# A change to a kernel

A Trainium2 kernel in Tile for eight cores. Each change is traced through the code before it is run; then its result is given, and at the end why.

## The inputs

From the reference program:

~~~python
kernel_name = 'mk_seq_postln_d1_jaxref_r8_e421c1'
~~~

The reference program's inputs, by name, type and shape, before any split over the cores:

~~~text
L0_attn_x: bfloat16 [4, 256, 512]
L0_attn_wq: bfloat16 [512, 512]
L0_attn_wk: bfloat16 [512, 512]
L0_attn_wv: bfloat16 [512, 512]
L0_attn_wo: bfloat16 [512, 512]
L0_ffn_w_gate: bfloat16 [1376, 512]
L0_ffn_w_up: bfloat16 [1376, 512]
L0_ffn_w_down: bfloat16 [512, 1376]
~~~

## The kernel

This version passes the check below.

~~~python
import numpy as np
import ml_dtypes
from concourse import mybir
import concourse.bass as bass
BF = mybir.dt.bfloat16
F32 = mybir.dt.float32
I8 = mybir.dt.int8
ALU = mybir.AluOpType
ACTF = mybir.ActivationFunctionType
AX = mybir.AxisListType
BIG = -30000.0
CUT = 0.5 - 2.0 ** -17
EPS = 1e-5
INTER = 1376
NBLK = 11
BANK = 2048
def input_shard_spec():
    return {"L0_attn_x": (("core_a", "core_b"), None, None)}
def _bits(a):
    return np.ascontiguousarray(a.astype(ml_dtypes.bfloat16)).view(np.float32)
def _tables():
    t = np.arange(256).astype(np.float64)
    cs = np.stack([np.cos(t), np.sin(t)], axis=1)
    eye = np.eye(128)
    row = np.arange(128)
    pm = ((row[:, None] // 16) % 2 == np.arange(2)[None, :]).astype(float)
    one = np.stack([row % 32 == 16, row % 32 == 0], axis=1).astype(float)
    st_f32 = np.concatenate([cs[:128], cs[128:], pm, one], axis=1)
    static = np.concatenate([_bits(np.concatenate([eye, eye[:, :64]], axis=1)),
                             st_f32.astype(np.float32)], axis=1)
    dyn = []
    for h in range(2):
        qa, qb = 64 * h + np.arange(64), 192 - 64 * h + np.arange(64)
        q = np.r_[qb, qa]
        k = np.arange(128)
        diag = np.concatenate([np.where(k[None, :] + 128 <= qb[:, None], 0.0, BIG),
                               np.where(k[None, :] <= qa[:, None], 0.0, BIG)], axis=0)
        dyn.append(np.concatenate([_bits(diag), (0.25 * cs[q]).astype(np.float32)], axis=1))
    return np.ascontiguousarray(static), np.ascontiguousarray(np.concatenate(dyn, axis=0))
def kernel(tc, ins, outs):
    nc = tc.nc
    out = outs[0]
    x = ins["L0_attn_x"]
    st_n, dy_n = _tables()
    st_d = nc.inline_tensor(st_n, name="tabstatic")
    dy_d = nc.inline_tensor(dy_n, name="tabcore")
    MM = nc.tensor.matmul
    ET = mybir.EngineType
    with tc.sbuf_pool(name="sb", bufs=1) as sb, tc.psum_pool(name="ps", bufs=1) as ps, \
            tc.manual_schedule(engines={ET.PE, ET.DVE, ET.Activation, ET.Pool}):
        def bank(b, n=1, name=None, dt=F32):
            return ps.tile([128, n, 512 if dt == F32 else 1024], dt, offset=b * BANK, name=name)
        stf = sb.tile([128, 104], F32, name="stf")
        dyf = sb.tile([128, 66], F32, name="dyf")
        st, dy = stf[:].bitcast(BF), dyf[:].bitcast(BF)
        xq = sb.tile([128, 512], BF, name="xq")
        xT = sb.tile([128, 4, 256], BF, name="xT")
        wkT = [sb.tile([128, 4, 256], BF, name=f"wkT{i}") for i in range(2)]
        wqT = [sb.tile([128, 4, 256], BF, name=f"wqT{i}") for i in range(2)]
        wvT = sb.tile([128, 4, 512], BF, name="wvT")
        woT = sb.tile([128, 4, 512], BF, name="woT")
        wgT = sb.tile([128, 4, INTER], BF, name="wgT")
        wuT = sb.tile([128, 4, INTER], BF, name="wuT")
        wdT = sb.tile([128, NBLK, 512], BF, name="wdT")
        warm = sb.tile([128, 512], BF, name="warm")
        nc.vector.memset(warm[:], 0.0)
        wk, wq = ins["L0_attn_wk"], ins["L0_attn_wq"]
        wd = ins["L0_ffn_w_down"]
        nc.sync.dma_start_transpose(out=xT[:], in_=x[0])
        for i in range(2):
            nc.sync.dma_start_transpose(out=wkT[i][:], in_=wk[256 * i:256 * i + 256, :])
            nc.sync.dma_start_transpose(out=wqT[i][:], in_=wq[256 * i:256 * i + 256, :])
        nc.sync.dma_start_transpose(out=wvT[:], in_=ins["L0_attn_wv"][:, :])
        nc.sync.dma_start_transpose(out=woT[:], in_=ins["L0_attn_wo"][:, :])
        nc.sync.dma_start_transpose(out=wgT[:], in_=ins["L0_ffn_w_gate"][:, :])
        nc.sync.dma_start_transpose(out=wuT[:], in_=ins["L0_ffn_w_up"][:, :])
        nc.sync.dma_start_transpose(out=wdT[:, 0:10, :], in_=wd[:, 0:1280])
        nc.sync.dma_start_transpose(out=wdT[:, 10:11, :], in_=wd[:, INTER - 128:INTER])
        nc.scalar.dma_start(out=stf[:], in_=st_d[:, :])
        half = nc.gpsimd.partition_id() % 2
        nc.gpsimd.dma_start(out=xq[0:64, :], in_=x[0, bass.ds(192 - half * 64, 64), :])
        nc.gpsimd.dma_start(out=xq[64:128, :], in_=x[0, bass.ds(half * 64, 64), :])
        nc.gpsimd.dma_start(out=dyf[:], in_=dy_d[bass.ds(half * 128, 128), :])
        eye, eyeX = st[:, 0:128], st[:, 0:192]
        sf = stf[:, 96:104]
        pmask = [sf[:, 4:5], sf[:, 5:6]]
        onec = [sf[:, 6:7], sf[:, 7:8]]
        diag = dy[:, 0:128]
        qcs = dyf[:, 64:66]
        vS = sb.tile([128, 2, 32, 17], BF, name="vS")
        P = [sb.tile([128, 4, 256], BF, name=f"P{g}") for g in range(8)]
        qm = [sb.tile([128, 256], BF, name=f"qm{t}") for t in range(4)]
        mhalf = sb.tile([128, 1], F32, name="mhalf")
        for t in range(4):
            nc.gpsimd.memset(qm[t][:], 0.0)
        nc.gpsimd.memset(vS[:, :, :, 16:17], 1.0)
        nc.gpsimd.memset(mhalf[:], -0.5)
        wm = bank(0, name="wm")
        for i in range(7):
            MM(wm[:, 0, :], warm[:, 0:128], warm[:], start=True, stop=True)
        S = [bank(2 * s, 2, name=f"S{s}") for s in range(2)]
        for s in range(2):
            nc.vector.memset(S[s][64:128].rearrange("p r (a c) -> p r a c", a=2)[:, :, :, 0:128], BIG)
        xqT = sb.tile([128, 4, 128], BF, name="xqT")
        kr = [[sb.tile([128, 256], BF, name=f"kr{b}{i}") for b in range(2)] for i in range(2)]
        qr = [sb.tile([128, 256], BF, name=f"qr{i}") for i in range(2)]
        kT = [[sb.tile([128, 2, 256], BF, name=f"kT{i}{p}") for p in range(2)] for i in range(2)]
        qS = [[sb.tile([128, 2, 128], BF, name=f"qS{i}{p}") for p in range(2)] for i in range(2)]
        def rope(pk, dst, cos, sin, nm, pool=False):
            ts = sb.tile([128, 256], F32, name=nm + "s")
            nc.scalar.mul(ts[:], pk, sin)
            te = ts[:].rearrange("p (i e) -> p i e", e=2)
            de = dst[:].rearrange("p (i e) -> p i e", e=2)
            if pool:
                tcs = sb.tile([128, 256], F32, name=nm + "c")
                nc.scalar.mul(tcs[:], pk, cos)
                ce = tcs[:].rearrange("p (i e) -> p i e", e=2)
                nc.gpsimd.tensor_tensor(de[:, :, 0], ce[:, :, 0], te[:, :, 1], ALU.subtract)
                nc.gpsimd.tensor_tensor(de[:, :, 1], ce[:, :, 1], te[:, :, 0], ALU.add)
            else:
                pe = pk.rearrange("p (i e) -> p i e", e=2)
                nc.vector.scalar_tensor_tensor(de[:, :, 0], pe[:, :, 0], cos, te[:, :, 1], ALU.mult, ALU.subtract)
                nc.vector.scalar_tensor_tensor(de[:, :, 1], pe[:, :, 1], cos, te[:, :, 0], ALU.mult, ALU.add)
        def kproj(i):
            pk = bank(4, name=f"pk{i}")
            for b in range(2):
                for k in range(4):
                    MM(pk[:, 0, 256 * b:256 * b + 256], xT[:, k, 128 * b:128 * b + 128], wkT[i][:, k, :],
                       start=(b == 0 and k == 0), stop=(k == 3), skip_group_check=True)
            return pk
        def krope(i, pk):
            for b in range(2):
                rope(pk[:, 0, 256 * b:256 * b + 256], kr[i][b], sf[:, 2 * b:2 * b + 1], sf[:, 2 * b + 1:2 * b + 2],
                     f"kt{i}{b}", pool=(i == 1))
        def qproj(i):
            pq = bank(5, name=f"pq{i}")
            for k in range(4):
                MM(pq[:, 0, 0:256], xqT[:, k, :], wqT[i][:, k, :], start=(k == 0), stop=(k == 3))
            return pq
        def qrope(i, pq):
            rope(pq[:, 0, 0:256], qr[i], qcs[:, 0:1], qcs[:, 1:2], f"qt{i}", pool=(i == 1))
        def ktrans(i):
            kp = bank(6, name=f"kp{i}", dt=BF)[:, 0, 0:512]
            for b in range(2):
                for t in range(2):
                    nc.tensor.transpose(kp[:, 256 * t + 128 * b:256 * t + 128 * b + 128],
                                        kr[i][b][:, 128 * t:128 * t + 128], eye)
            for p in range(2):
                dst = kT[i][p][:].rearrange("p a b -> p (a b)")
                if i == 0 and p == 0:
                    nc.vector.tensor_scalar(dst, kp, pmask[p], onec[p], ALU.mult, ALU.add)
                else:
                    nc.scalar.activation(dst, kp, ACTF.Identity, scale=pmask[p], bias=onec[p])
        def qtrans(i):
            qp = bank(7, name=f"qp{i}", dt=BF)[:, 0, 0:256]
            for t in range(2):
                nc.tensor.transpose(qp[:, 128 * t:128 * t + 128], qr[i][:, 128 * t:128 * t + 128], eye)
            for p in range(2):
                dst = qS[i][p][:].rearrange("p a b -> p (a b)")
                if i == 0 and p == 0:
                    nc.vector.tensor_scalar(dst, qp, pmask[p], None, ALU.mult)
                else:
                    nc.scalar.mul(dst, qp, pmask[p])
            for t in range(2):
                for p in range(2):
                    nc.gpsimd.tensor_copy(
                        qm[2 * i + t][:, 128 * p:128 * p + 128].rearrange("q (r c) -> q r c", c=32)[:, :, 16 * p:16 * p + 16],
                        qr[i][:, 128 * t:128 * t + 128].rearrange("q (r c) -> q r c", c=32)[:, :, 16 * p:16 * p + 16])
        def vproj(b):
            pv = bank(6 + b, name=f"pv{b}")[:, 0, :]
            for k in range(4):
                MM(pv, xT[:, k, 128 * b:128 * b + 128], wvT[:, k, :], start=(k == 0), stop=(k == 3))
            nc.scalar.copy(vS[:, b, :, 0:16], pv.rearrange("p (h d) -> p h d", d=16))
        def smask(g):
            s = g % 2
            for rr in range(2):
                for p in range(2):
                    MM(S[s][:, rr, 256 * p + 128:256 * p + 256], eye, diag,
                       start=(p == 0), stop=False, skip_group_check=True)
        def smm(g):
            t, s = g // 2, g % 2
            i, tt = t // 2, t % 2
            for p in range(2):
                for rr in range(2):
                    r = slice(64 * s + 32 * rr, 64 * s + 32 * rr + 32)
                    o = 256 * p
                    MM(S[s][0:64, rr, o:o + 256], qS[i][p][r, tt, 0:64], kT[i][p][r, tt, :],
                       start=False, stop=True, skip_group_check=True)
                    MM(S[s][64:128, rr, o + 128:o + 256], qS[i][p][r, tt, 64:128], kT[i][p][r, tt, 0:128],
                       start=False, stop=True, skip_group_check=True)
        def smax(g):
            t, s = g // 2, g % 2
            dst = qm[t][:, 16:240].rearrange("q (p c) -> q c p", p=2)[:, 64 * s:64 * s + 33:32, :]
            nc.vector.tensor_reduce(dst, S[s][:].rearrange("p r (a c) -> p r a c", a=2),
                                    axis=AX.X, op=ALU.max, negate=True)
        T = {}
        qN = [sb.tile([128, 2, 128], BF, name=f"qN{t}") for t in range(4)]
        def talloc(g):
            T[g] = bank(4 + 2 * (g % 2), 2, name=f"T{g}")
        def qneg(t):
            talloc(2 * t)
            qp = T[2 * t][:, 1, 384:512].bitcast(BF)
            for p in range(2):
                nc.tensor.transpose(qp[:, 128 * p:128 * p + 128], qm[t][:, 128 * p:128 * p + 128], eye)
            nc.scalar.copy(qN[t][:].rearrange("p a b -> p (a b)"), qp)
        def tmask(g):
            for rr in range(2):
                for p in range(2):
                    o = 192 * p
                    MM(T[g][:, rr, o + 64:o + 192], diag, st[:, 64:192], start=(p == 0), stop=False, skip_group_check=True)
        def tmm(g):
            t, s = g // 2, g % 2
            i, tt = t // 2, t % 2
            for p in range(2):
                for rr in range(2):
                    r = slice(64 * s + 32 * rr, 64 * s + 32 * rr + 32)
                    o = 192 * p
                    MM(T[g][:, rr, o:o + 128], kT[i][p][r, tt, 0:128], qN[t][r, p, :],
                       start=False, stop=True, skip_group_check=True)
                    MM(T[g][:, rr, o + 128:o + 192], kT[i][p][r, tt, 128:256], qN[t][r, p, 0:64],
                       start=False, stop=True, skip_group_check=True)
            nc.scalar.activation(P[g][:, :, 0:192].rearrange("p (r a) c -> p r a c", r=2),
                                 T[g][:, :, 0:384].rearrange("p r (a c) -> p r a c", a=2), ACTF.Exp)
        rsum = sb.tile([128, 32], F32, name="rsum")
        an = [sb.tile([128, 128], BF, name=f"an{t}") for t in range(4)]
        aT = [sb.tile([128, 128], BF, name=f"aT{t}") for t in range(4)]
        def pvout(g):
            return T[g][:, 0, 384:452].rearrange("p (h d) -> p h d", d=17)
        def pvmm(g):
            o = pvout(g)
            for j in range(4):
                for b in range(2):
                    MM(o[:, j, :], P[g][:, j, 128 * b:128 * b + 128], vS[:, b, 4 * g + j, :],
                       start=(j == 0 and b == 0), stop=(b == 1), skip_group_check=True)
        def pvmul(g):
            t, s = g // 2, g % 2
            o = pvout(g)
            rs = rsum[:, 4 * g:4 * g + 4]
            nc.vector.reciprocal(rs.unsqueeze(2), o[:, :, 16:17])
            nc.vector.tensor_mul(an[t][:, 64 * s:64 * s + 64].rearrange("p (h d) -> p h d", d=16),
                                 o[:, :, 0:16], rs.unsqueeze(2).broadcast_to([128, 4, 16]))
        pk = kproj(0)
        krope(0, pk)
        xqp = bank(6, name="xqp", dt=BF)[:, 0, 0:512]
        for k in range(4):
            nc.tensor.transpose(xqp[:, 128 * k:128 * k + 128], xq[:, 128 * k:128 * k + 128], eye)
        nc.vector.tensor_copy(xqT[:].rearrange("p a b -> p (a b)"), xqp)
        pq = qproj(0)
        qrope(0, pq)
        ktrans(0)
        qtrans(0)
        for g in range(8):
            nc.gpsimd.memset(P[g][:, :, 192:256], 0.0)
        smask(0)
        smm(0)
        smax(0)
        pk = kproj(1)
        smask(1)
        smm(1)
        smax(1)
        krope(1, pk)
        pq = qproj(1)
        qrope(1, pq)
        ktrans(1)
        qtrans(1)
        vproj(0)
        vproj(1)
        for t in range(4):
            if t < 3:
                smask(2 * t + 2)
                smm(2 * t + 2)
                smax(2 * t + 2)
            if t >= 1:
                pvmul(2 * t - 1)
            qneg(t)
            if t < 3:
                smask(2 * t + 3)
                smm(2 * t + 3)
                smax(2 * t + 3)
            tmask(2 * t)
            tmm(2 * t)
            talloc(2 * t + 1)
            tmask(2 * t + 1)
            tmm(2 * t + 1)
            pvmm(2 * t)
            pvmul(2 * t)
            pvmm(2 * t + 1)
        pvmul(7)
        scr = sb.tile([128, 1], F32, name="scr")
        nc.scalar.activation(scr[:], P[7][:, 3, 191:192], ACTF.Silu)
        po = bank(2, name="po")[:, 0, :]
        MM(po, eye, xq[:], start=True, stop=False)
        for t in range(4):
            ap = bank(t % 2, name=f"ap{t}", dt=BF)[:, 0, 0:128]
            nc.tensor.transpose(ap, an[t][:], eye)
            nc.vector.tensor_copy(aT[t][:], ap)
            MM(po, aT[t][:], woT[:, t, :], start=False, stop=(t == 3))
        def lnstats(ys, nm):
            n = len(ys)
            bs = sb.tile([128, n, 6], F32, name=nm + "st")
            mv = sb.tile([128, 2], F32, name=nm + "mv")
            ve = sb.tile([128, 1], F32, name=nm + "ve")
            rs = sb.tile([128, 1], F32, name=nm + "rs")
            nm_ = sb.tile([128, 1], F32, name=nm + "nm")
            for i, y in enumerate(ys):
                nc.vector.bn_stats(bs[:, i, :], y)
            nc.vector.bn_aggr(mv[:], bs[:])
            nc.gpsimd.tensor_scalar(ve[:], mv[:, 1:2], EPS, None, ALU.add)
            nc.gpsimd.tensor_tensor(rs[:], ve[:], mhalf[:], ALU.pow)
            nc.vector.scalar_tensor_tensor(nm_[:], mv[:, 0:1], -1.0, rs[:], ALU.mult, ALU.mult)
            return mv, rs, nm_
        hb = [sb.tile([128, 256], BF, name=f"hb{i}") for i in range(2)]
        hf = [sb.tile([128, 256], F32, name=f"hf{i}") for i in range(2)]
        hT = [sb.tile([128, 2, 128], BF, name=f"hT{i}") for i in range(2)]
        mv, rs, nmr = lnstats([po], "l1")
        nc.vector.tensor_scalar(hb[0][:], po[:, 0:256], mv[:, 0:1], rs[:], ALU.subtract, ALU.mult)
        nc.scalar.activation(hb[1][:], po[:, 256:512], ACTF.Identity, scale=rs[:], bias=nmr[:])
        for i in range(2):
            hp = bank(i, name=f"hp{i}", dt=BF)[:, 0, 0:256]
            for k in range(2):
                nc.tensor.transpose(hp[:, 128 * k:128 * k + 128], hb[i][:, 128 * k:128 * k + 128], eye)
            if i == 0:
                nc.vector.tensor_copy(hT[i][:].rearrange("p a b -> p (a b)"), hp)
            else:
                nc.scalar.copy(hT[i][:].rearrange("p a b -> p (a b)"), hp)
        for i in range(2):
            nc.vector.tensor_scalar(hf[i][:], po[:, 256 * i:256 * i + 256], mv[:, 0:1], rs[:], ALU.subtract, ALU.mult)
        qb = [sb.tile([128, 4, 128], BF, name=f"qb{i}") for i in range(4)]
        groups = [(0, 4), (4, 8), (8, 10), (10, 11)]
        gub = [(4, 5), (6, 7), (0, 1), (3, 3)]
        for gi, (b0, b1) in enumerate(groups):
            w = 128 * (b1 - b0)
            if gi < 3:
                pg = bank(gub[gi][0], name=f"pg{gi}")[:, 0, 0:w]
                pu = bank(gub[gi][1], name=f"pu{gi}")[:, 0, 0:w]
            else:
                both = bank(3, name="pgu")[:, 0, :]
                pg, pu = both[:, 0:w], both[:, 256:256 + w]
            for ps_, wt in ((pg, wgT), (pu, wuT)):
                for b in range(b0, b1):
                    c0 = 128 * b if b < 10 else INTER - 128
                    sl = slice(128 * (b - b0), 128 * (b - b0) + 128)
                    for k in range(4):
                        MM(ps_[:, sl], wt[:, k, c0:c0 + 128], hT[k // 2][:, k % 2, :], start=(k == 0), stop=(k == 3))
            s = sb.tile([128, 512], F32, name=f"s{gi}")
            v = sb.tile([128, 512], F32, name=f"v{gi}")
            cl = sb.tile([128, 512], F32, name=f"cl{gi}")
            q8 = sb.tile([128, 512], I8, name=f"q8{gi}")
            nc.scalar.activation(s[:, :w], pg, ACTF.Silu, scale=1.0 / 128)
            nc.vector.tensor_mul(v[:, :w], pu, s[:, :w])
            nc.vector.tensor_scalar(cl[:, :w], v[:, :w], CUT, -CUT, ALU.min, ALU.max)
            nc.vector.tensor_sub(q8[:, :w], v[:, :w], cl[:, :w])
            nc.scalar.mul(qb[gi][:, 0:b1 - b0, :].rearrange("p a b -> p (a b)"), q8[:, :w], 128.0)
        nc.gpsimd.memset(qb[3][0:32, 0, :], 0.0)
        pd = [bank(4 + i, name=f"pd{i}")[:, 0, 0:256] for i in range(2)]
        def down(i, blks):
            for b in blks:
                gi = [j for j, (b0, b1) in enumerate(groups) if b0 <= b < b1][0]
                MM(pd[i], qb[gi][:, b - groups[gi][0], :], wdT[:, b, 256 * i:256 * i + 256],
                   start=(b == 0), stop=(b == NBLK - 1))
        down(0, range(10))
        down(1, range(4))
        down(0, [10])
        down(1, range(4, 11))
        c2 = [sb.tile([128, 256], F32, name=f"c2{i}") for i in range(2)]
        q2 = [sb.tile([128, 256], I8, name=f"q2{i}") for i in range(2)]
        y2 = [sb.tile([128, 256], F32, name=f"y2{i}") for i in range(2)]
        ob = sb.tile([128, 512], BF, name="ob")
        for i in range(2):
            nc.vector.tensor_scalar(c2[i][:], pd[i], CUT, -CUT, ALU.min, ALU.max)
            nc.vector.tensor_sub(q2[i][:], pd[i], c2[i][:])
            nc.vector.tensor_add(y2[i][:], hf[i][:], q2[i][:])
        mv2, rs2, nmr2 = lnstats([y2[0][:], y2[1][:]], "l2")
        nc.vector.tensor_scalar(ob[:, 0:256], y2[0][:], mv2[:, 0:1], rs2[:], ALU.subtract, ALU.mult)
        nc.scalar.activation(ob[:, 256:512], y2[1][:], ACTF.Identity, scale=rs2[:], bias=nmr2[:])
        every = sb.tile([128, 8, 512], BF, name="every")
        with tc.collective(replica_groups=[list(range(8))], shared_outs=[every[:]], sems=1) as cc:
            (recv,) = cc.sems
            cc.remote_dma_broadcast_einops(every[:], ob[:], remote_sem=recv, repeat="R p f -> S p R f")
            cc.wait_inc(recv, 16, acquire=[every[:]])
        ev = every[:].rearrange("p (b h) c -> p h b c", h=2)
        od = out.rearrange("b (q p) c -> q p b c", p=64)
        for h in range(2):
            nc.sync.dma_start(out=od[3 - h], in_=ev[0:64, h])
            nc.scalar.dma_start(out=od[h], in_=ev[64:128, h])
~~~

## The check

Each version is built for the chip and then run in the instruction-level simulator with its race detector on. The run must end, and the outputs must be finite and agree with the reference within bounds. A version can fail by a data race, a semaphore race, a deadlock, NaN or inf, wrong values, a read of memory that it has not written, or a refusal by the build. The simulator fills memory that was never written with NaN and refuses most reads of bytes that still belong to an earlier tile. Tile gives a tile its slot at its first write; tiles of one tag take their slots in the order in which the code first writes them, while other ready work may be reordered; a deadlock over slots is found when the kernel is built.

## Change 1, to the kernel above

~~~diff
--- before.py
+++ after.py
@@ -63,7 +63,6 @@
         wuT = sb.tile([128, 4, INTER], BF, name="wuT")
         wdT = sb.tile([128, NBLK, 512], BF, name="wdT")
         warm = sb.tile([128, 512], BF, name="warm")
-        nc.vector.memset(warm[:], 0.0)
         wk, wq = ins["L0_attn_wk"], ins["L0_attn_wq"]
         wd = ins["L0_ffn_w_down"]
         nc.sync.dma_start_transpose(out=xT[:], in_=x[0])
@@ -91,7 +90,8 @@
         P = [sb.tile([128, 4, 256], BF, name=f"P{g}") for g in range(8)]
         qm = [sb.tile([128, 256], BF, name=f"qm{t}") for t in range(4)]
         mhalf = sb.tile([128, 1], F32, name="mhalf")
-        for t in range(4):
+        nc.vector.memset(warm[:], 0.0)
+        for t in range(2):
             nc.gpsimd.memset(qm[t][:], 0.0)
         nc.gpsimd.memset(vS[:, :, :, 16:17], 1.0)
         nc.gpsimd.memset(mhalf[:], -0.5)
@@ -104,70 +104,58 @@
         xqT = sb.tile([128, 4, 128], BF, name="xqT")
         kr = [[sb.tile([128, 256], BF, name=f"kr{b}{i}") for b in range(2)] for i in range(2)]
         qr = [sb.tile([128, 256], BF, name=f"qr{i}") for i in range(2)]
-        kT = [[sb.tile([128, 2, 256], BF, name=f"kT{i}{p}") for p in range(2)] for i in range(2)]
-        qS = [[sb.tile([128, 2, 128], BF, name=f"qS{i}{p}") for p in range(2)] for i in range(2)]
-        def rope(pk, dst, cos, sin, nm, pool=False):
+        kT = [[sb.tile([128, 256], BF, name=f"kT{t}{p}") for p in range(2)] for t in range(4)]
+        qS = [[sb.tile([128, 128], BF, name=f"qS{t}{p}") for p in range(2)] for t in range(4)]
+        kbank = [[4, 5], [5, 6]]
+        qbank = [7, 7]
+        ktb = [[6, 4], [6, 7]]
+        qtb = [[5, 7], [6, 7]]
+        pk, pq = {}, {}
+        def kproj(i, b):
+            pk[i, b] = bank(kbank[i][b], name=f"pk{i}{b}")[:, 0, 0:256]
+            for k in range(4):
+                MM(pk[i, b], xT[:, k, 128 * b:128 * b + 128], wkT[i][:, k, :], start=(k == 0), stop=(k == 3))
+        def qproj(i):
+            pq[i] = bank(qbank[i], name=f"pq{i}")[:, 0, 0:256]
+            for k in range(4):
+                MM(pq[i], xqT[:, k, :], wqT[i][:, k, :], start=(k == 0), stop=(k == 3))
+        def rope(src, dst, cos, sin, nm):
             ts = sb.tile([128, 256], F32, name=nm + "s")
-            nc.scalar.mul(ts[:], pk, sin)
+            nc.scalar.mul(ts[:], src, sin)
             te = ts[:].rearrange("p (i e) -> p i e", e=2)
             de = dst[:].rearrange("p (i e) -> p i e", e=2)
-            if pool:
-                tcs = sb.tile([128, 256], F32, name=nm + "c")
-                nc.scalar.mul(tcs[:], pk, cos)
-                ce = tcs[:].rearrange("p (i e) -> p i e", e=2)
-                nc.gpsimd.tensor_tensor(de[:, :, 0], ce[:, :, 0], te[:, :, 1], ALU.subtract)
-                nc.gpsimd.tensor_tensor(de[:, :, 1], ce[:, :, 1], te[:, :, 0], ALU.add)
-            else:
-                pe = pk.rearrange("p (i e) -> p i e", e=2)
-                nc.vector.scalar_tensor_tensor(de[:, :, 0], pe[:, :, 0], cos, te[:, :, 1], ALU.mult, ALU.subtract)
-                nc.vector.scalar_tensor_tensor(de[:, :, 1], pe[:, :, 1], cos, te[:, :, 0], ALU.mult, ALU.add)
-        def kproj(i):
-            pk = bank(4, name=f"pk{i}")
+            pe = src.rearrange("p (i e) -> p i e", e=2)
+            nc.vector.scalar_tensor_tensor(de[:, :, 0], pe[:, :, 0], cos, te[:, :, 1], ALU.mult, ALU.subtract)
+            nc.vector.scalar_tensor_tensor(de[:, :, 1], pe[:, :, 1], cos, te[:, :, 0], ALU.mult, ALU.add)
+        def krope(i, b):
+            rope(pk[i, b], kr[i][b], sf[:, 2 * b:2 * b + 1], sf[:, 2 * b + 1:2 * b + 2], f"kt{i}{b}")
+        def qrope(i):
+            rope(pq[i], qr[i], qcs[:, 0:1], qcs[:, 1:2], f"qt{i}")
+        def ktrans(i, tt, vec):
+            t = 2 * i + tt
+            kp = bank(ktb[i][tt], name=f"kp{t}", dt=BF)[:, 0, 0:256]
             for b in range(2):
-                for k in range(4):
-                    MM(pk[:, 0, 256 * b:256 * b + 256], xT[:, k, 128 * b:128 * b + 128], wkT[i][:, k, :],
-                       start=(b == 0 and k == 0), stop=(k == 3), skip_group_check=True)
-            return pk
-        def krope(i, pk):
-            for b in range(2):
-                rope(pk[:, 0, 256 * b:256 * b + 256], kr[i][b], sf[:, 2 * b:2 * b + 1], sf[:, 2 * b + 1:2 * b + 2],
-                     f"kt{i}{b}", pool=(i == 1))
-        def qproj(i):
-            pq = bank(5, name=f"pq{i}")
-            for k in range(4):
-                MM(pq[:, 0, 0:256], xqT[:, k, :], wqT[i][:, k, :], start=(k == 0), stop=(k == 3))
-            return pq
-        def qrope(i, pq):
-            rope(pq[:, 0, 0:256], qr[i], qcs[:, 0:1], qcs[:, 1:2], f"qt{i}", pool=(i == 1))
-        def ktrans(i):
-            kp = bank(6, name=f"kp{i}", dt=BF)[:, 0, 0:512]
-            for b in range(2):
-                for t in range(2):
-                    nc.tensor.transpose(kp[:, 256 * t + 128 * b:256 * t + 128 * b + 128],
-                                        kr[i][b][:, 128 * t:128 * t + 128], eye)
-            for p in range(2):
-                dst = kT[i][p][:].rearrange("p a b -> p (a b)")
-                if i == 0 and p == 0:
-                    nc.vector.tensor_scalar(dst, kp, pmask[p], onec[p], ALU.mult, ALU.add)
+                nc.tensor.transpose(kp[:, 128 * b:128 * b + 128], kr[i][b][:, 128 * tt:128 * tt + 128], eye)
+            for p in range(2):
+                if vec:
+                    nc.vector.tensor_scalar(kT[t][p][:], kp, pmask[p], onec[p], ALU.mult, ALU.add)
                 else:
-                    nc.scalar.activation(dst, kp, ACTF.Identity, scale=pmask[p], bias=onec[p])
-        def qtrans(i):
-            qp = bank(7, name=f"qp{i}", dt=BF)[:, 0, 0:256]
-            for t in range(2):
-                nc.tensor.transpose(qp[:, 128 * t:128 * t + 128], qr[i][:, 128 * t:128 * t + 128], eye)
-            for p in range(2):
-                dst = qS[i][p][:].rearrange("p a b -> p (a b)")
-                if i == 0 and p == 0:
-                    nc.vector.tensor_scalar(dst, qp, pmask[p], None, ALU.mult)
+                    nc.scalar.activation(kT[t][p][:], kp, ACTF.Identity, scale=pmask[p], bias=onec[p])
+        def qtrans(i, tt, vec):
+            t = 2 * i + tt
+            qp = bank(qtb[i][tt], name=f"qp{t}", dt=BF)[:, 0, 0:128]
+            nc.tensor.transpose(qp, qr[i][:, 128 * tt:128 * tt + 128], eye)
+            for p in range(2):
+                if vec:
+                    nc.vector.tensor_scalar(qS[t][p][:], qp, pmask[p], None, ALU.mult)
                 else:
-                    nc.scalar.mul(dst, qp, pmask[p])
-            for t in range(2):
-                for p in range(2):
-                    nc.gpsimd.tensor_copy(
-                        qm[2 * i + t][:, 128 * p:128 * p + 128].rearrange("q (r c) -> q r c", c=32)[:, :, 16 * p:16 * p + 16],
-                        qr[i][:, 128 * t:128 * t + 128].rearrange("q (r c) -> q r c", c=32)[:, :, 16 * p:16 * p + 16])
+                    nc.scalar.mul(qS[t][p][:], qp, pmask[p])
+            for p in range(2):
+                nc.gpsimd.tensor_copy(
+                    qm[t][:, 128 * p:128 * p + 128].rearrange("q (r c) -> q r c", c=32)[:, :, 16 * p:16 * p + 16],
+                    qr[i][:, 128 * tt:128 * tt + 128].rearrange("q (r c) -> q r c", c=32)[:, :, 16 * p:16 * p + 16])
         def vproj(b):
-            pv = bank(6 + b, name=f"pv{b}")[:, 0, :]
+            pv = bank(4 + b, name=f"pv{b}")[:, 0, :]
             for k in range(4):
                 MM(pv, xT[:, k, 128 * b:128 * b + 128], wvT[:, k, :], start=(k == 0), stop=(k == 3))
             nc.scalar.copy(vS[:, b, :, 0:16], pv.rearrange("p (h d) -> p h d", d=16))
@@ -179,14 +167,13 @@
                        start=(p == 0), stop=False, skip_group_check=True)
         def smm(g):
             t, s = g // 2, g % 2
-            i, tt = t // 2, t % 2
             for p in range(2):
                 for rr in range(2):
                     r = slice(64 * s + 32 * rr, 64 * s + 32 * rr + 32)
                     o = 256 * p
-                    MM(S[s][0:64, rr, o:o + 256], qS[i][p][r, tt, 0:64], kT[i][p][r, tt, :],
+                    MM(S[s][0:64, rr, o:o + 256], qS[t][p][r, 0:64], kT[t][p][r, :],
                        start=False, stop=True, skip_group_check=True)
-                    MM(S[s][64:128, rr, o + 128:o + 256], qS[i][p][r, tt, 64:128], kT[i][p][r, tt, 0:128],
+                    MM(S[s][64:128, rr, o + 128:o + 256], qS[t][p][r, 64:128], kT[t][p][r, 0:128],
                        start=False, stop=True, skip_group_check=True)
         def smax(g):
             t, s = g // 2, g % 2
@@ -210,14 +197,13 @@
                     MM(T[g][:, rr, o + 64:o + 192], diag, st[:, 64:192], start=(p == 0), stop=False, skip_group_check=True)
         def tmm(g):
             t, s = g // 2, g % 2
-            i, tt = t // 2, t % 2
             for p in range(2):
                 for rr in range(2):
                     r = slice(64 * s + 32 * rr, 64 * s + 32 * rr + 32)
                     o = 192 * p
-                    MM(T[g][:, rr, o:o + 128], kT[i][p][r, tt, 0:128], qN[t][r, p, :],
+                    MM(T[g][:, rr, o:o + 128], kT[t][p][r, 0:128], qN[t][r, p, :],
                        start=False, stop=True, skip_group_check=True)
-                    MM(T[g][:, rr, o + 128:o + 192], kT[i][p][r, tt, 128:256], qN[t][r, p, 0:64],
+                    MM(T[g][:, rr, o + 128:o + 192], kT[t][p][r, 128:256], qN[t][r, p, 0:64],
                        start=False, stop=True, skip_group_check=True)
             nc.scalar.activation(P[g][:, :, 0:192].rearrange("p (r a) c -> p r a c", r=2),
                                  T[g][:, :, 0:384].rearrange("p r (a c) -> p r a c", a=2), ACTF.Exp)
@@ -239,62 +225,92 @@
             nc.vector.reciprocal(rs.unsqueeze(2), o[:, :, 16:17])
             nc.vector.tensor_mul(an[t][:, 64 * s:64 * s + 64].rearrange("p (h d) -> p h d", d=16),
                                  o[:, :, 0:16], rs.unsqueeze(2).broadcast_to([128, 4, 16]))
-        pk = kproj(0)
-        krope(0, pk)
         xqp = bank(6, name="xqp", dt=BF)[:, 0, 0:512]
+        kproj(0, 0)
+        kproj(0, 1)
+        krope(0, 0)
         for k in range(4):
             nc.tensor.transpose(xqp[:, 128 * k:128 * k + 128], xq[:, 128 * k:128 * k + 128], eye)
         nc.vector.tensor_copy(xqT[:].rearrange("p a b -> p (a b)"), xqp)
-        pq = qproj(0)
-        qrope(0, pq)
-        ktrans(0)
-        qtrans(0)
+        krope(0, 1)
+        qproj(0)
+        qrope(0)
+        smask(0)
+        ktrans(0, 0, True)
+        qtrans(0, 0, True)
+        smask(1)
+        smm(0)
+        smax(0)
+        smm(1)
+        smax(1)
+        ktrans(0, 1, False)
+        qtrans(0, 1, False)
         for g in range(8):
             nc.gpsimd.memset(P[g][:, :, 192:256], 0.0)
-        smask(0)
-        smm(0)
-        smax(0)
-        pk = kproj(1)
-        smask(1)
-        smm(1)
-        smax(1)
-        krope(1, pk)
-        pq = qproj(1)
-        qrope(1, pq)
-        ktrans(1)
-        qtrans(1)
+        for t in range(2, 4):
+            nc.gpsimd.memset(qm[t][:], 0.0)
+        kproj(1, 0)
+        kproj(1, 1)
+        qproj(1)
+        krope(1, 0)
+        krope(1, 1)
+        smask(2)
+        smm(2)
+        smax(2)
+        qrope(1)
         vproj(0)
         vproj(1)
+        ktrans(1, 0, False)
+        ktrans(1, 1, False)
+        qneg(0)
+        smask(3)
+        smm(3)
+        smax(3)
         for t in range(4):
-            if t < 3:
-                smask(2 * t + 2)
-                smm(2 * t + 2)
-                smax(2 * t + 2)
-            if t >= 1:
-                pvmul(2 * t - 1)
-            qneg(t)
-            if t < 3:
-                smask(2 * t + 3)
-                smm(2 * t + 3)
-                smax(2 * t + 3)
-            tmask(2 * t)
-            tmm(2 * t)
-            talloc(2 * t + 1)
-            tmask(2 * t + 1)
-            tmm(2 * t + 1)
+            if t == 0:
+                tmask(0)
+                tmm(0)
+                qtrans(1, 0, False)
+                qtrans(1, 1, False)
+                talloc(1)
+                tmask(1)
+                tmm(1)
+            else:
+                talloc(2 * t + 1)
+                tmask(2 * t + 1)
+                tmask(2 * t)
+                tmm(2 * t)
+                tmm(2 * t + 1)
+            if t < 2:
+                smask(2 * t + 4)
+                smm(2 * t + 4)
+                smax(2 * t + 4)
             pvmm(2 * t)
             pvmul(2 * t)
+            if t < 2:
+                smask(2 * t + 5)
+                smm(2 * t + 5)
+                smax(2 * t + 5)
+            if t < 3:
+                qneg(t + 1)
             pvmm(2 * t + 1)
-        pvmul(7)
+            pvmul(2 * t + 1)
         scr = sb.tile([128, 1], F32, name="scr")
         nc.scalar.activation(scr[:], P[7][:, 3, 191:192], ACTF.Silu)
         po = bank(2, name="po")[:, 0, :]
         MM(po, eye, xq[:], start=True, stop=False)
+        ap = [bank(t % 2, name=f"ap{t}", dt=BF)[:, 0, 0:128] for t in range(4)]
+        for t in range(2):
+            nc.tensor.transpose(ap[t], an[t][:], eye)
+            nc.vector.tensor_copy(aT[t][:], ap[t])
         for t in range(4):
-            ap = bank(t % 2, name=f"ap{t}", dt=BF)[:, 0, 0:128]
-            nc.tensor.transpose(ap, an[t][:], eye)
-            nc.vector.tensor_copy(aT[t][:], ap)
             MM(po, aT[t][:], woT[:, t, :], start=False, stop=(t == 3))
+            if t < 2:
+                nc.tensor.transpose(ap[t + 2], an[t + 2][:], eye)
+                nc.vector.tensor_copy(aT[t + 2][:], ap[t + 2])
+        wm2 = bank(3, name="wm2")
+        for i in range(8):
+            MM(wm2[:, 0, :], warm[:, 0:128], warm[:], start=True, stop=True)
         def lnstats(ys, nm):
             n = len(ys)
             bs = sb.tile([128, n, 6], F32, name=nm + "st")
~~~

### Trace

1. Hunks, in order.
 - The `warm` memset moves below the `P` and `qm` tile creation; the Pool memset of `qm` covers only t=0,1 there.
 - `kT` becomes [128,256] and `qS` [128,128], indexed by t=0..3. Bank tables `kbank`, `qbank`, `ktb` and `qtb` appear. `kproj` is per (i,b), `ktrans` and `qtrans` per (i,tt). The Pool rope path goes. `vproj` moves from banks 6,7 to 4,5.
 - `smm` and `tmm` index `kT[t][p]` and `qS[t][p]`.
 - The main sequence is rewritten: early `smask`, `qneg(0)` ahead of the loop, `qneg(t + 1)` inside it, `tmask(2t+1)` before `tmask(2t)`.
 - The `ap` tiles are made as a list, two transposes ahead; `wm2` on bank 3 gets eight matmuls.

2. Is `warm` written before its first read? `nc.vector.memset(warm[:], 0.0)` still stands above `MM(wm[:, 0, :], warm[:, 0:128], warm[:], ...)`. No line between touches `warm`. The later `wm2` reads use the same bytes, which nothing rewrites.

3. Does every `qm[t]` get its zeros before its pieces? qm[0] and qm[1] are cleared at the top on Pool; `qtrans(0,0)` and `qtrans(0,1)` copy into them later on Pool, and `smax(0..3)` write other columns later. qm[2] and qm[3] are cleared by `for t in range(2, 4)` after `qtrans(0, 1, False)`. Their first other writers are `qtrans(1,0)`, `qtrans(1,1)` and `smax(4)`, all further down. For p=0 the copies fill columns 32r..32r+15 and smax writes 16+32k; for p=1 they fill 128+32r+16.. and smax writes 128+32k. They are disjoint, and the memset precedes both.

4. Do the fixed bank placements nest properly? PE, DVE, ACT and Pool keep written order, so a tile whose last access is written below the first write of an overlapping tile can deadlock: it does if that access is on the same engine as the write, or needs work queued behind it. Tracing the prologue by bank:
 - Bank 4: pk00 (read by `krope(0,0)`), kp1 (`ktrans(0,1)`), pv0, then T0.
 - Bank 5: pk01 (`krope(0,1)`), qp0 (`qtrans(0,0)`, after that rope), pk10 (`kproj(1,0)`), pv1 (after `krope(1,0)`), then T0.
 - Bank 6: xqp (copied to `xqT`), kp0, pk11 (`krope(1,1)`), kp2, qp2, then T1.
 - Bank 7: pq0 (`qrope(0)`), qp1, pq1 (`qrope(1)`), kp3 (after `qrope(1)`), qp3, then T1.
 In each chain the reader of one tile is written above the first writer of the next. xqp is created before `kproj`, but bank 6 has no earlier tile, so its early creation is harmless.

5. T0 is first written in `qneg(0)`, at bank 5 columns 384:512. Are pv0 and pv1 drained? `nc.scalar.copy(vS[:, b, :, 0:16], ...)` runs inside `vproj(0)` and `vproj(1)`, written earlier. T1 is first written by `tmask(1)`, after both `qtrans(1, ...)` have had qp2 and qp3 read. The Pool copies there read `qr`, not PSUM.

6. The loop by hand.
 - t=0: `tmask(0)`, `tmm(0)`, T1 work, `smask(4)`/`smm(4)`/`smax(4)`, `pvmm(0)`, `pvmul(0)`, group 5, `qneg(1)`, `pvmm(1)`, `pvmul(1)`. `qneg(1)` opens T2 on banks 4,5, and T0's last reader is `pvmul(0)`, above it.
 - t=1: T3 opens on banks 6,7 after `pvmul(1)`; then `tmask(3)`, `tmask(2)`, `tmm(2)`, `tmm(3)`. Groups 6 and 7 follow; `qneg(2)` opens T4 after `pvmul(2)`.
 - t=3: T6 came from `qneg(3)`, T7 opens after `pvmul(5)`, and `qneg` is skipped.
 No tile of the pair is used after its successor begins.

7. Are the max rows ready? `qneg(0)` follows smax(0), smax(1); `qneg(1)` follows smax(2) before the loop and smax(3); `qneg(2)` follows smax(4), smax(5); `qneg(3)` follows smax(6), smax(7). `smm(2)` uses kT[1] and qS[1], written in `ktrans(0,1)`/`qtrans(0,1)`. `smm(4)` uses kT[2] and qS[2], and `qtrans(1,0)` is emitted in t=0 just before `talloc(1)`. All producers come first.

8. Do the accumulate bits survive the interleave? The Trainium skill's PSUM page says `first_mm` clears a whole bank over the quadrants written. In S, `smask` starts only at p=0, so the p=1 mask overwrites clear columns; `smm` adds on columns 128:256 and overwrites 0:128 on partitions 0:64. Columns 0:128 on partitions 64:128 keep the BIG memset, since only bits are cleared. Each S tile sees smask, smm, smax in turn: smask(1) touches banks 2,3 while smm(0) uses 0,1. In T, `tmask(3)` before `tmask(2)` concerns other banks. `pvmm` with `start` at j=0,b=0 clears bank 4 or 6 only after the Exp has read the scores, because it needs `P[g]`. `kproj` now has one group per bank, so its plain flags suffice.

9. Can PE writes meet a reader in one bank? `qneg`'s scalar copy reads T bank 5 while `tmask` will write that bank; Tile serialises same-bank pairs of different engines within a tensor. In S and T each bank takes one 32-row tile through rr, as r = 64s+32rr, with full-height matmuls before it. pv0 and pv1 lie in separate banks.

10. Are the operands legal? Rope for i=1 now uses `scalar_tensor_tensor` with `pe` in PSUM, `te` and `cos` in SBUF: one tensor input from PSUM, which the PSUM page permits, and all start at partition 0. kT slices [32,128] and [32,256] and qS slices [32,64] match the contraction rows of their partners. `kp` fits 256 of 1024 bf16. Space shrinks, since the three `...c` temporaries vanish.

11. Tail: `ap` is four tiles on banks 0,1,0,1. ap[2] is first written inside t=0, after `tensor_copy(aT[0][:], ap[0])`; ap[3] in t=1, after ap[1]'s copy. A slot is taken at first write, so creating the list early binds nothing. S0's last reader, smax(6), and S1's, smax(7), lie in trip t=1, far above. aT[2] and aT[3] are written before trips 2 and 3 read them. `wm2` in bank 3 follows S1 and precedes `pgu`, with no reader; po sits in bank 2.

12. Names: pk{i}{b}, kp{t}, qp{t}, kT{t}{p} and wm2 are unique, and no stale `tt` or `kT[i]` index remains in `smm` or `tmm`.

13. Weighing: no fault emerges. The riskiest new access is T2's first write in `qneg(t + 1)` over T0, closed by `pvmul(2 * t)` standing above it. The forecast is that the version should pass, with residual doubt over bank reuse in the prologue.

Verdict before the run: it passes the check (chance of passing: 88 in 100).

### Result

The version passed the check.

## Why change 1 passed

A near version deadlocked:

~~~text
concourse.bass_interp.DeadlockException: Deadlock detected!
Tile xqp_200 (needed by I-215, InstMatmult from kernel.py::233) is waiting for a slot of tag 'offset=4096 bytes=2048 bufs=1 align_bytes=32' of pool 'ps' (bufs=1); live tiles on the bytes of that tag's free slots: S1_161.
If tiles on the same bytes must be live at the same time, give one of them other bytes, for example with offset= or a larger ring window.
Core 0, ins I-216, InstMatmult from kernel.py::233 deadlocked waiting for instruction I-215, InstMatmult from kernel.py::233 to start in instruction I-216
[cut]
~~~

From that version to this one (the hunks that bear on the fault; 2 others are left out):

~~~diff
--- before.py
+++ after.py
@@ -108,7 +108,7 @@
         qS = [[sb.tile([128, 128], BF, name=f"qS{t}{p}") for p in range(2)] for t in range(4)]
         kbank = [[4, 5], [5, 6]]
-        qbank = [6, 7]
-        ktb = [[7, 3], [4, 7]]
-        qtb = [[2, 4], [5, 6]]
+        qbank = [7, 7]
+        ktb = [[6, 4], [6, 7]]
+        qtb = [[5, 7], [6, 7]]
         pk, pq = {}, {}
         def kproj(i, b):
@@ -226,5 +226,5 @@
             nc.vector.tensor_mul(an[t][:, 64 * s:64 * s + 64].rearrange("p (h d) -> p h d", d=16),
                                  o[:, :, 0:16], rs.unsqueeze(2).broadcast_to([128, 4, 16]))
-        xqp = bank(2, name="xqp", dt=BF)[:, 0, 0:512]
+        xqp = bank(6, name="xqp", dt=BF)[:, 0, 0:512]
         kproj(0, 0)
         kproj(0, 1)
~~~

The easiest place to break is a temporary placed by `bank(...)` on bytes that a long-lived tile holds. `S = [bank(2 * s, 2, ...)]` gives S[1] banks 2 and 3, offset 4096. The early `nc.vector.memset(S[s][64:128]...)` is its first write, and it stays live until `smax(7)` in trip t=1.

The near version wrote `xqp = bank(2, ...)`. The message names that pair: `xqp_200` waits for `offset=4096 bytes=2048`, and `S1_161` is live there. S1 can be freed only after `smask(1)` and later matmuls, which stand below the `xqp` transposes on PE, an engine that `tc.manual_schedule` keeps in written order. Neither can go first.

The passing line `xqp = bank(6, ...)` avoids S1. It is bank 6's first tile, and `nc.vector.tensor_copy(xqT[:]..., xqp)` frees it before kp0. The kernel before the change used bank 6 too.

The tables matter alike: the near version's `ktb = [[7, 3], ...]` and `qtb = [[2, 4], ...]` put kp1 and qp0 on S1's banks as well, likely the same deadlock (not run). The new tables use only banks 4 to 7.

The deciding rule, that overlapping tiles cannot both be live, is in the message. No program was built, so nothing of it reaches a chip.

The trace in hindsight. Step 4 decided it: it states the deadlock rule, walks banks 4 to 7, and notes for xqp that "bank 6 has no earlier tile". Step 11 adds that S0 and S1 end at `smax(6)` and `smax(7)`, which covers the later tiles on banks 0 to 3. Step 13 ranked T2 over T0 as riskiest; the near run failed elsewhere, at xqp against S1.

One false phrase, in step 1: "`tmask(2t+1)` before `tmask(2t)`". In trip t=0 `tmask(0)` comes first; the reversed order is in the `else` branch, t=1 to 3. Step 6 has it right. The bank chains, trip order and column counts recount correctly.

The pass settles the doubt over bank reuse in the prologue, for build and simulator.

To carry over. When a change reassigns PSUM temporaries to fixed banks under a manual schedule, check each new bank against every tile already written there whose last use stands further down, including tiles opened by an early memset.
